# First full version: fused cross-attention and quantised gated feed-forward block, hand-synchronised on five engines

A Trainium2 kernel in raw Bass, reviewed for correctness before it was run.

## The reference

~~~python
import numpy as np
import jax
import jax.numpy as jnp
def _softmax(x, axis=-1):
    return jax.nn.softmax(x, axis=axis)
def _gelu(x):
    return jax.nn.gelu(x, approximate=True)
def _silu(x):
    return jax.nn.silu(x)
def _sigmoid(x):
    return jax.nn.sigmoid(x)
def _layernorm(x, axis=-1, eps=1e-05):
    m = jnp.mean(x, axis=axis, keepdims=True)
    v = jnp.var(x, axis=axis, keepdims=True)
    return (x - m) / jnp.sqrt(v + eps)
def _scatter_add(tgt, idx, src, axis=0):
    return tgt.at[idx].add(src)
def _segment_sum(src, seg, n):
    return jax.ops.segment_sum(src, seg, n)
kernel_name = 'mk_xattn_ffn_d1_seqx_r8_8ed88a'
def setup_inputs(seed: int=0):
    np.random.seed(seed)
    _w = jnp.asarray
    def _rec_inputs():
        import jax
        import jax.numpy as jnp
        _rk = jax.random.key(seed)
        x = 7.22e-05 + 1 * jax.random.normal(jax.random.fold_in(_rk, 1), (8, 56, 128), jnp.float32)
        _lenS = 56 - jax.random.randint(jax.random.fold_in(_rk, 7), (8,), 0, max(1, 56 // 4) + 1, jnp.int32)
        _lenS2 = 1500 - jax.random.randint(jax.random.fold_in(_rk, 8), (8,), 0, max(1, 1500 // 4) + 1, jnp.int32)
        _ctx_1024P = jax.random.normal(jax.random.fold_in(_rk, 11), (8, 16, 128), jnp.float32)
        _ctx_1024c = jax.random.dirichlet(jax.random.fold_in(_rk, 511), 0.3 * jnp.ones((16,), jnp.float32), (8, 1500))
        _ctx_1024t = jnp.einsum('bsk,bkd->bsd', _ctx_1024c, _ctx_1024P)
        _ctx_1024t = _ctx_1024t * jax.lax.rsqrt(jnp.mean(jnp.square(_ctx_1024t)) + 1e-12) * 0.953939
        ctx_1024 = 4.13588e-05 + 0.999923 * (_ctx_1024t + 0.3 * jax.random.normal(jax.random.fold_in(_rk, 611), (8, 1500, 128), jnp.float32))
        return (x, ctx_1024)
    x, ctx_1024 = _rec_inputs()
    def _L0_xattn_setup():
        import jax, jax.numpy as jnp
        import numpy as np
        DIM = 128
        HEADS = 16
        DIM_HEAD = 64
        SCALE = DIM_HEAD ** (-0.5)
        EPS = 1e-05
        def stable_layernorm(x, g):
            x = x / jax.lax.stop_gradient(jnp.max(x, axis=-1, keepdims=True))
            mean = jnp.mean(x, axis=-1, keepdims=True)
            var = jnp.mean(jnp.square(x - mean), axis=-1, keepdims=True)
            return (x - mean) * jax.lax.rsqrt(var + EPS) * g
        key = jax.random.key(seed)
        ks = jax.random.split(key, 6)
        b, n, m = (4, 256, 256)
        inner = HEADS * DIM_HEAD
        return {'x': jax.random.normal(ks[0], (b, n, DIM), jnp.float32), 'context': jax.random.normal(ks[1], (b, m, DIM), jnp.float32), 'Wq': jax.random.normal(ks[2], (DIM, inner), jnp.float32) * 0.02, 'Wkv': jax.random.normal(ks[3], (DIM, 2 * inner), jnp.float32) * 0.02, 'Wo': jax.random.normal(ks[4], (inner, DIM), jnp.float32) * 0.02, 'g_in': jnp.ones((DIM,), jnp.float32), 'g_out': jnp.ones((DIM,), jnp.float32), 'null_kv': jax.random.normal(ks[5], (2, DIM_HEAD), jnp.float32)}
    _L0_xattn_all = _L0_xattn_setup()
    _L0_xattn_in = {k: v for k, v in _L0_xattn_all.items() if k in ('Wq', 'Wkv', 'Wo', 'g_in', 'g_out', 'null_kv')}
    del _L0_xattn_all
    def _L0_ffn_setup():
        import jax, jax.numpy as jnp
        import numpy as np
        HIDDEN = 128
        INNER = 512
        def _weight_quant(w):
            scale = 1.0 / jnp.clip(jnp.mean(jnp.abs(w)), 1e-05)
            wq = jnp.clip(jnp.round(w * scale), -1.0, 1.0) / scale
            return w + jax.lax.stop_gradient(wq - w)
        def _act_quant(x):
            scale = 127.0 / jnp.clip(jnp.max(jnp.abs(x), axis=-1, keepdims=True), 1e-05)
            xq = jnp.clip(jnp.round(x * scale), -128.0, 127.0) / scale
            return x + jax.lax.stop_gradient(xq - x)
        def _bitlinear(x, w):
            return jnp.einsum('bsi,oi->bso', _act_quant(x), _weight_quant(w))
        key = jax.random.key(seed)
        k0, k1, k2, k3 = jax.random.split(key, 4)
        x = jax.random.normal(k0, (4, 256, HIDDEN), dtype=jnp.float32)
        w_gate = jax.random.normal(k1, (INNER, HIDDEN), dtype=jnp.float32) / np.sqrt(HIDDEN)
        w_up = jax.random.normal(k2, (INNER, HIDDEN), dtype=jnp.float32) / np.sqrt(HIDDEN)
        w_down = jax.random.normal(k3, (HIDDEN, INNER), dtype=jnp.float32) / np.sqrt(INNER)
        return {'x': x, 'w_gate': w_gate, 'w_up': w_up, 'w_down': w_down}
    _L0_ffn_all = _L0_ffn_setup()
    _L0_ffn_in = {k: v for k, v in _L0_ffn_all.items() if k in ('w_gate', 'w_up', 'w_down')}
    del _L0_ffn_all
    return {'x': x, 'ctx_1024': ctx_1024, 'L0_xattn_Wq': _L0_xattn_in['Wq'], 'L0_xattn_Wkv': _L0_xattn_in['Wkv'], 'L0_xattn_Wo': _L0_xattn_in['Wo'], 'L0_xattn_g_in': _L0_xattn_in['g_in'], 'L0_xattn_g_out': _L0_xattn_in['g_out'], 'L0_xattn_null_kv': _L0_xattn_in['null_kv'], 'L0_ffn_w_gate': _L0_ffn_in['w_gate'], 'L0_ffn_w_up': _L0_ffn_in['w_up'], 'L0_ffn_w_down': _L0_ffn_in['w_down']}
def reference(x, ctx_1024, L0_xattn_Wq, L0_xattn_Wkv, L0_xattn_Wo, L0_xattn_g_in, L0_xattn_g_out, L0_xattn_null_kv, L0_ffn_w_gate, L0_ffn_w_up, L0_ffn_w_down):
    import jax
    import jax.numpy as jnp
    def _L0_xattn_ref(x, context, Wq, Wkv, Wo, g_in, g_out, null_kv):
        import jax, jax.numpy as jnp
        import numpy as np
        DIM = 128
        HEADS = 16
        DIM_HEAD = 64
        SCALE = DIM_HEAD ** (-0.5)
        EPS = 1e-05
        def stable_layernorm(x, g):
            x = x / jax.lax.stop_gradient(jnp.max(x, axis=-1, keepdims=True))
            mean = jnp.mean(x, axis=-1, keepdims=True)
            var = jnp.mean(jnp.square(x - mean), axis=-1, keepdims=True)
            return (x - mean) * jax.lax.rsqrt(var + EPS) * g
        b, n, _ = x.shape
        x = stable_layernorm(x, g_in)
        q = x @ Wq
        kv = context @ Wkv
        k, v = jnp.split(kv, 2, axis=-1)
        def to_heads(t):
            return t.reshape(b, t.shape[1], HEADS, DIM_HEAD).transpose(0, 2, 1, 3)
        q, k, v = (to_heads(q), to_heads(k), to_heads(v))
        nk = jnp.broadcast_to(null_kv[0], (b, HEADS, 1, DIM_HEAD))
        nv = jnp.broadcast_to(null_kv[1], (b, HEADS, 1, DIM_HEAD))
        k = jnp.concatenate([nk, k], axis=2)
        v = jnp.concatenate([nv, v], axis=2)
        q = q * SCALE
        sim = jnp.einsum('bhid,bhjd->bhij', q, k)
        attn = jax.nn.softmax(sim.astype(jnp.float32), axis=-1).astype(sim.dtype)
        out = jnp.einsum('bhij,bhjd->bhid', attn, v)
        out = out.transpose(0, 2, 1, 3).reshape(b, n, HEADS * DIM_HEAD)
        out = out @ Wo
        return stable_layernorm(out, g_out)
    def _L0_ffn_ref(x, w_gate, w_up, w_down):
        import jax, jax.numpy as jnp
        import numpy as np
        HIDDEN = 128
        INNER = 512
        def _weight_quant(w):
            scale = 1.0 / jnp.clip(jnp.mean(jnp.abs(w)), 1e-05)
            wq = jnp.clip(jnp.round(w * scale), -1.0, 1.0) / scale
            return w + jax.lax.stop_gradient(wq - w)
        def _act_quant(x):
            scale = 127.0 / jnp.clip(jnp.max(jnp.abs(x), axis=-1, keepdims=True), 1e-05)
            xq = jnp.clip(jnp.round(x * scale), -128.0, 127.0) / scale
            return x + jax.lax.stop_gradient(xq - x)
        def _bitlinear(x, w):
            return jnp.einsum('bsi,oi->bso', _act_quant(x), _weight_quant(w))
        gate = jax.nn.silu(_bitlinear(x, w_gate))
        up = _bitlinear(x, w_up)
        return _bitlinear(gate * up, w_down)
    x = x + _L0_xattn_ref(_layernorm(x, axis=-1), ctx_1024, L0_xattn_Wq, L0_xattn_Wkv, L0_xattn_Wo, L0_xattn_g_in, L0_xattn_g_out, L0_xattn_null_kv)
    x = x + _L0_ffn_ref(_layernorm(x, axis=-1), L0_ffn_w_gate, L0_ffn_w_up, L0_ffn_w_down)
    return x
_drawn_inputs = setup_inputs
def setup_inputs(seed=0):
    import zlib
    import numpy as np
    out = dict(_drawn_inputs(seed))
    spreads = {'L0_xattn_g_in': (1.0, 0.6), 'L0_xattn_g_out': (1.0, 0.2)}
    factors = {'L0_xattn_Wq': 3.82, 'L0_xattn_null_kv': 8.0}
    for name, (base, spread) in spreads.items():
        noise = np.random.default_rng([zlib.crc32(name.encode()), seed]).standard_normal(out[name].shape)
        drawn = base * np.exp(spread * noise) if base else spread * noise
        out[name] = jnp.asarray(drawn.astype(out[name].dtype))
    for name, factor in factors.items():
        out[name] = (out[name] * factor).astype(out[name].dtype)
    return out
~~~

## The kernel

A first version; none has passed the check yet.

The kernel runs the whole layer for eight batches as one software pipeline. Keys and values are folded away: scores are (q·Wkᵀ)·ctxᵀ and outputs are (P·ctx)·Wv·Wo, with the large products done as three float32r passes over high and low halves. Tiles of 8 queries × 16 heads stream through scores, softmax, transpose and context product, while one spare PSUM bank serves preparation of the next batch and the output projection, norms and ternary feed-forward of the previous pair of batches. Groups 1 and 2 run in a hardware loop, and every dependency is a counted semaphore.

~~~python
from contextlib import ExitStack
import concourse.bass as bass
from concourse import mybir
ALU = mybir.AluOpType
ACT = mybir.ActivationFunctionType
AX = mybir.AxisListType
F32 = mybir.dt.float32
F32R = mybir.dt.float32r
BF16 = mybir.dt.bfloat16
P = 128
B, N, D = 8, 56, 128
M = 1500
H, DH = 16, 64
INNER = H * DH
FF = 512
PAIRS = H // 2
QT = P // H
TILES = N // QT
ROWS = TILES * P
CH, CR = 12, 125
BANK, BANKS = 500, 3
CB = CH // BANKS
NB = 2
GROUPS = B // NB
GR = NB * N
SLOTS = NB * TILES
TA = 4
CA = TA * P
CBW = ROWS - CA
EPS = 1e-5
ROUND = 1.5 * 2.0 ** 23
SCALE = DH ** -0.5
PREP = [(0, 0, "q"), (1, 0, "qk0"), (2, 0, "ct0"), (3, 0, "ct1"), (4, 0, "ct2"), (5, 0, "qk1")]
FINISH = [(6, 0, "u0"), (6, 1, "u1"), (7, 1, "o"), (9, 1, "xt"), (10, 1, "gate"), (11, 1, "up"),
          (12, 1, "ht"), (13, 1, "down")]
WEIGHTS = [(6, 1, "wsum"), (9, 1, "wgT"), (10, 1, "wuT"), (11, 1, "wdT"), (12, 1, "nvoT"), (13, 1, "nvo")]
START = ["wk0", "wk1", "ct0", "ct1", "ct2", "xT", "q", "qk0", "qk1"]
SPLIT = ("qk0", "qk1", "ct0", "ct1", "ct2")
SPLITS = len(SPLIT)
N_START = len(START)
N_FIRST = NB * len(PREP) + len(WEIGHTS)
N_MIDDLE = NB * len(PREP) + len(FINISH)
FINISH_OPS = 24
class Sides:
    def __init__(self, kind, g):
        self.n = self.split = self.prepared = 0
        self.base, self.split_base = 0, 0
        if kind == "first":
            self.base, self.split_base = N_START, SPLITS
        elif kind in ("middle", "last"):
            self.base = N_START + N_FIRST + N_MIDDLE * (g - 1)
            self.split_base = SPLITS * (NB * g + 1)
        elif kind == "end":
            self.base = N_START + N_FIRST + N_MIDDLE * (GROUPS - 1) - len(PREP)
        self.prepared_at = self.base
    def take(self, name):
        self.n += 1
        if name in SPLIT:
            self.split += 1
        if name == PREP[-1][2]:
            self.prepared_at = self.base + self.n
        return self.base + (self.n - 1), self.split_base + (self.split - 1)
def steps_at(kind, u, place):
    j, v = divmod(u, TILES)
    steps = [] if kind == "last" and j == NB - 1 else [(n, j) for s, p, n in PREP if (s, p) == (v, place)]
    return steps + [(n, 0) for s, p, n in (WEIGHTS if kind == "first" else FINISH) if (s, p) == (u, place)]
def wait(eng, semaphore, value):
    if isinstance(value, int) and value <= 0:
        return
    eng.wait_ge(semaphore, value)
def row(tensor, index):
    if isinstance(index, int):
        return tensor[0:GR, index, :]
    return tensor[0:GR, bass.ds(index, 1), :].rearrange("p a d -> p (a d)")
def build(nc, x, ctx, Wq, Wkv, Wo, g_in, g_out, null_kv, w_gate, w_up, w_down,
          identity, query_of, head_window, out):
    with ExitStack() as stack:
        def sb(name, shape, dt=F32):
            return stack.enter_context(nc.sbuf_tensor(name, shape, dt))
        def psum(name, shape, dt=F32):
            return stack.enter_context(nc.psum_tensor(name, shape, dt))
        def sem(name):
            return stack.enter_context(nc.semaphore(name))
        scores = psum("scores", [P, BANKS, 512])
        probsT = psum("probsT", [P, CH, P])
        attn = psum("attn", [P, 512])
        side = psum("side", [P, 512])
        side16 = side[:].bitcast(BF16)
        raw = sb("raw", [P, CH, D])
        ctx_hi = sb("ctx_hi", [P, 2, CH, D], F32R)
        ctx_lo = sb("ctx_lo", [P, 2, CH, D], F32R)
        ctxT_hi = sb("ctxT_hi", [P, 2, M], F32R)
        ctxT_lo = sb("ctxT_lo", [P, 2, M], F32R)
        qk_hi = sb("qk_hi", [P, 2, ROWS], F32R)
        qk_lo = sb("qk_lo", [P, 2, ROWS], F32R)
        qT = sb("qT", [P, 2, ROWS // 2])
        probs = sb("probs", [P, 2, M + 4])
        pT_hi = sb("pT_hi", [P, CH, ROWS], F32R)
        pT_lo = sb("pT_lo", [P, CH, ROWS], F32R)
        attnT = sb("attnT", [P, NB * ROWS])
        null_probs = sb("null_probs", [P, GROUPS * SLOTS])
        null_sel = sb("null_sel", [P, SLOTS, QT])
        wq = sb("wq", [P, INNER])
        wkT = sb("wkT", [P, PAIRS, D])
        wv = sb("wv", [P, INNER])
        wo = sb("wo", [P, PAIRS, D])
        ff_gate = sb("ff_gate", [P, FF], BF16)
        ff_up = sb("ff_up", [P, FF], BF16)
        ff_down = sb("ff_down", [P, FF], BF16)
        ff_q = sb("ff_q", [P, FF], BF16)
        work = sb("work", [P, 3 * FF])
        uT = work[:, 0:PAIRS * GR].rearrange("p (h n) -> p h n", h=PAIRS)
        hidden = work[0:GR, PAIRS * GR:PAIRS * GR + FF]
        ident = sb("ident", [P, P])
        ident16 = sb("ident16", [P, P], BF16)
        ones = sb("ones", [P, P])
        sel = sb("sel", [P, QT])
        null_v = sb("null_v", [P, 1])
        null_k = sb("null_k", [P, 1])
        nvo = sb("nvo", [P, D])
        gin = sb("gin", [P, 1])
        gout = sb("gout", [P, D])
        xin = sb("xin", [P, GROUPS, D])
        xnT = sb("xnT", [P, GROUPS * GR])
        xw = attnT[0:GR, 0:GROUPS * D].rearrange("p (g d) -> p g d", g=GROUPS)
        wk = attnT[:, GROUPS * D:GROUPS * D + INNER]
        window = attnT[:, GROUPS * D + INNER:GROUPS * D + INNER + 240].rearrange("p (a b) -> p a b", b=15)
        stats = sb("stats", [P, GROUPS, 6])
        mv = sb("mv", [P, GROUPS, 2])
        ve = sb("ve", [P, GROUPS])
        rstd = sb("rstd", [P, GROUPS])
        mxs = sb("mxs", [P, GROUPS])
        minus_half = sb("minus_half", [P, GROUPS])
        part_max = sb("part_max", [P, 2, 2])
        neg_max = sb("neg_max", [P, 2])
        part_sum = sb("part_sum", [P, 2, BANKS])
        row_sum = sb("row_sum", [P, 2])
        inv_sum = sb("inv_sum", [P, 2])
        wabs = sb("wabs", [P, 3])
        wmean = sb("wmean", [P, 3])
        wscale = sb("wscale", [P, 3])
        x2 = work[:, 0:D]
        hqT = work[:, D:3 * D].bitcast(BF16).rearrange("p (k n) -> p k n", n=P)
        yq = work[:, 3 * D:3 * D + D // 2].bitcast(BF16)
        yqT = work[:, 4 * D:4 * D + D // 2].bitcast(BF16)
        z = work[:, PAIRS * GR + FF:PAIRS * GR + FF + D]
        result = sb("result", [P, D])
        f = sb("f", [P, 16])
        x_loaded = sem("x_loaded")
        small_loaded = sem("small_loaded")
        wk_loaded = sem("wk_loaded")
        wq_loaded = sem("wq_loaded")
        late_loaded = sem("late_loaded")
        ctx_loaded = sem("ctx_loaded")
        constants_set = sem("constants_set")
        start_step = sem("start_step")
        xn_ready = sem("xn_ready")
        root_asked = sem("root_asked")
        root_done = sem("root_done")
        side_filled = sem("side_filled")
        side_drained = sem("side_drained")
        side_rounded = sem("side_rounded")
        side_tanh = sem("side_tanh")
        ctx_split = sem("ctx_split")
        scores_ready = sem("scores_ready")
        maxima_found = sem("maxima_found")
        neg_max_ready = sem("neg_max_ready")
        exp_done = sem("exp_done")
        sum_found = sem("sum_found")
        inv_ready = sem("inv_ready")
        probs_ready = sem("probs_ready")
        probsT_ready = sem("probsT_ready")
        pT_hi_ready = sem("pT_hi_ready")
        pT_lo_ready = sem("pT_lo_ready")
        attn_ready = sem("attn_ready")
        attn_drained = sem("attn_drained")
        finish_step = sem("finish_step")
        weights_step = sem("weights_step")
        weights_quantised = sem("weights_quantised")
        null_sel_ready = sem("null_sel_ready")
        rows_quantised = sem("rows_quantised")
        out_written = sem("out_written")
        x_rows = x.rearrange("b n d -> (b n) d")
        out_rows = out.rearrange("b n d -> (b n) d")
        ctx_v = ctx.rearrange("b (p c) d -> b p c d", c=CH)
        attn_by_head = attnT[:].rearrange("p (t e i h) -> p t e i h", e=2, i=QT, h=PAIRS)
        def by_head(a, par, e):
            return a[:, par, :].rearrange("p (t e i h) -> p e h t i", e=2, i=QT, h=PAIRS)[:, e]
        block = stack.enter_context(nc.Block())
        @block.sync
        def _(sp):
            sp.dma_start(xin[0:GR, :, :], x_rows.rearrange("(g p) d -> p g d", p=GR)).then_inc(x_loaded, 16)
            sp.dma_start(ident[:], identity).then_inc(small_loaded, 16)
            sp.dma_start(raw[0:CR, :, :], ctx_v[0]).then_inc(ctx_loaded, 16)
            sp.dma_start(wk, Wkv[:, 0:INNER]).then_inc(wk_loaded, 16)
            sp.dma_start(gin[:], g_in.rearrange("(d a) -> d a", a=1)).then_inc(small_loaded, 16)
            for e in range(2):
                sp.dma_start(null_k[e * DH:(e + 1) * DH, :], null_kv[0:1, :].rearrange("a d -> d a")
                             ).then_inc(small_loaded, 16)
            sp.dma_start(wq[:], Wq).then_inc(wq_loaded, 16)
            def load(batch):
                sp.wait_ge(ctx_split, 2 * batch)
                sp.wait_ge(side_rounded, SPLITS * (batch - 1) + SPLITS - 1)
                src = ctx_v[batch] if isinstance(batch, int) else \
                    ctx_v[bass.ds(batch, 1)].rearrange("a p c d -> p (a c) d")
                sp.dma_start(raw[0:CR, :, :], src).then_inc(ctx_loaded, 16)
            def store(group):
                n = N_START + N_FIRST + N_MIDDLE * (group + 1)
                if isinstance(group, int):
                    n = N_START + N_FIRST + N_MIDDLE * (GROUPS - 1) - len(PREP) + \
                        len(FINISH) * (group - (GROUPS - 2))
                sp.wait_ge(side_drained, n)
                dst = out_rows[GR * group:GR * group + GR, :] if isinstance(group, int) else \
                    out_rows[bass.ds(group * GR, GR), :]
                sp.dma_start(dst, result[0:GR, :]).then_inc(out_written, 16)
            load(1)
            for e in range(2):
                sp.dma_start(null_v[e * DH:(e + 1) * DH, :], null_kv[1:2, :].rearrange("a d -> d a")
                             ).then_inc(late_loaded, 16)
            sp.dma_start(sel[:], query_of).then_inc(late_loaded, 16)
            sp.dma_start(window, head_window).then_inc(late_loaded, 16)
            sp.dma_start(gout[0:GR, :], g_out.rearrange("(a d) -> a d", a=1).broadcast_to((GR, D))
                         ).then_inc(late_loaded, 16)
            sp.dma_start(work[:, 0:FF].rearrange("p (b d) -> p b d", d=D),
                         w_gate.rearrange("(b p) d -> p b d", p=P)).then_inc(late_loaded, 16)
            sp.dma_start(work[:, FF:2 * FF].rearrange("p (b d) -> p b d", d=D),
                         w_up.rearrange("(b p) d -> p b d", p=P)).then_inc(late_loaded, 16)
            sp.dma_start(work[:, 2 * FF:3 * FF], w_down).then_inc(late_loaded, 16)
            sp.dma_start(wv[:], Wkv[:, INNER:2 * INNER]).then_inc(late_loaded, 16)
            sp.dma_start(wo[:], Wo.rearrange("(h p) d -> p h d", p=P)).then_inc(late_loaded, 16)
            load(2)
            with sp.Fori(1, GROUPS - 1) as g:
                load(NB * g + 1)
                load(NB * g + 2)
                store(g - 1)
            load(B - 1)
            store(GROUPS - 2)
            store(GROUPS - 1)
            sp.wait_ge(out_written, 16 * GROUPS)
        LATE = 16 * 10
        @block.gpsimd
        def _(pool):
            def root(cols, count):
                pool.wait_ge(root_asked, count)
                pool.tensor_tensor(rstd[0:GR, 0:cols], ve[0:GR, 0:cols], minus_half[0:GR, 0:cols],
                                   ALU.pow).then_inc(root_done, 1)
            def split_low(batch, par):
                pool.wait_ge(ctx_split, 2 * batch + 1)
                pool.tensor_tensor(ctx_lo[0:CR, par, :, :], raw[0:CR, :, :], ctx_hi[0:CR, par, :, :].bitcast(F32),
                                   ALU.subtract).then_inc(ctx_split, 1)
            def normalise(g, u):
                s, par = SLOTS * g + u, u % 2
                pool.wait_ge(inv_ready, s + 1)
                inv = inv_sum[:, par:par + 1]
                null_out = null_probs[:, s:s + 1] if isinstance(s, int) else null_probs[:, bass.ds(s, 1)]
                pool.tensor_tensor(null_out, probs[:, par, M:M + 1], inv, ALU.mult).then_inc(probs_ready, 1)
                pool.tensor_scalar(probs[:, par, 0:M], probs[:, par, 0:M], inv, 1.0, ALU.mult, ALU.mult
                                   ).then_inc(probs_ready, 1)
            def group(kind, g):
                for u in range(SLOTS):
                    j, v = divmod(u, TILES)
                    normalise(g, u)
                    if v == TILES - 1 and not (kind == "last" and j == NB - 1):
                        split_low(NB * g + j + 1, (j + 1) % 2)
                    if kind != "first" and u in (7, 8):
                        root(1, 2 + 2 * (g - 1) + (u - 7) + 1)
            pool.memset(minus_half[:], -0.5).then_inc(constants_set, 1)
            pool.memset(ones[:], 1.0).then_inc(constants_set, 1)
            pool.wait_ge(constants_set, 2)
            root(GROUPS, 1)
            root(GROUPS, 2)
            split_low(0, 0)
            group("first", 0)
            with pool.Fori(1, GROUPS - 1) as g:
                group("middle", g)
            group("last", GROUPS - 1)
            root(1, 2 + 2 * (GROUPS - 1) + 1)
            root(1, 2 + 2 * (GROUPS - 1) + 2)
        @block.scalar
        def _(act):
            def high_part(g, u):
                s = SLOTS * g + u - 2
                v, b = (u - 2) % TILES, NB * g + (u - 2) // TILES
                act.wait_ge(probsT_ready, s + 1)
                wait(act, attn_ready, 2 * (b - 1) + (1 if v < TA else 2))
                nc.scalar.copy(pT_hi[0:CR, :, v * P:(v + 1) * P], probsT[0:CR, :, :]).then_inc(pT_hi_ready, 1)
            def exps(g, u):
                s, par = SLOTS * g + u, u % 2
                act.wait_ge(neg_max_ready, s + 1)
                for k in range(BANKS):
                    n = BANK + (k == BANKS - 1)
                    nc.scalar.activation(probs[:, par, k * BANK:k * BANK + n], scores[:, k, 0:n], ACT.Exp,
                                         bias=neg_max[:, par:par + 1],
                                         accum_out=part_sum[:, par, k:k + 1]).then_inc(exp_done, 1)
            def side_step(name, sides, g, par):
                n, r = sides.take(name)
                if name in ("o", "wsum", "nvoT", "nvo", "up", "down", "xT"):
                    return
                act.wait_ge(side_filled, n + 1)
                if name in ("wk0", "wk1"):
                    k = int(name[2])
                    nc.scalar.copy(wkT[:, 4 * k:4 * k + 4, :].rearrange("p h d -> p (h d)"), side[:]
                                   ).then_inc(side_drained, 1)
                elif name in ("ct0", "ct1", "ct2"):
                    k = int(name[2])
                    nc.scalar.copy(ctxT_hi[:, par, k * BANK:(k + 1) * BANK], side[:, 0:BANK]
                                   ).then_inc(side_rounded, 1)
                elif name in ("qk0", "qk1"):
                    nc.scalar.copy(by_head(qk_hi, par, int(name[2])),
                                   side[:, 0:ROWS // 2].rearrange("p (h t i) -> p h t i", h=PAIRS, i=QT)
                                   ).then_inc(side_rounded, 1)
                elif name == "q":
                    nc.scalar.activation(qT[:, par, :].rearrange("p (i h) -> p h i", h=PAIRS),
                                         side[:, 0:ROWS // 2].rearrange("p (h i) -> p h i", h=PAIRS),
                                         ACT.Copy, scale=SCALE).then_inc(side_drained, 1)
                elif name in ("u0", "u1"):
                    k = int(name[1])
                    nc.scalar.copy(uT[:, 4 * k:4 * k + 4, :], side[:, 0:4 * GR].rearrange("p (h n) -> p h n", h=4)
                                   ).then_inc(side_drained, 1)
                elif name == "xt":
                    nc.scalar.copy(yqT[:, 0:GR], side16[:, 0:GR]).then_inc(side_drained, 1)
                elif name == "gate":
                    nc.scalar.activation(hidden, side[0:GR, :], ACT.Tanh, scale=f[0:GR, 4:5]).then_inc(side_tanh, 1)
                elif name == "ht":
                    nc.scalar.copy(hqT[:, :, 0:GR], side16[:, 0:FF].rearrange("p (k n) -> p k n", n=P)[:, :, 0:GR]
                                   ).then_inc(side_drained, 1)
                elif name in ("wgT", "wuT", "wdT"):
                    dst = {"wgT": ff_gate, "wuT": ff_up, "wdT": ff_down}[name]
                    nc.scalar.copy(dst[:], side16[:, 0:FF]).then_inc(side_drained, 1)
            def drain_attn(g, u):
                j, v = divmod(u, TILES)
                b = NB * g + j - 1
                second = v == 5
                act.wait_ge(attn_ready, 2 * b + 1 + second)
                base = ROWS * ((j + 1) % 2)
                lo, hi = (CA, ROWS) if second else (0, CA)
                nc.scalar.copy(attnT[:, base + lo:base + hi], attn[:, 0:hi - lo]).then_inc(attn_drained, 1)
            def group(kind, g):
                sides = Sides(kind, g)
                for u in range(SLOTS):
                    j, v = divmod(u, TILES)
                    if kind != "first" or u >= 2:
                        high_part(g, u)
                    exps(g, u)
                    for name, j_ in steps_at(kind, u, 0):
                        side_step(name, sides, g, (j + 1) % 2)
                    if v in (1, 5) and (kind != "first" or j == 1):
                        drain_attn(g, u)
                    for name, j_ in steps_at(kind, u, 1):
                        side_step(name, sides, g, (j + 1) % 2)
            sides = Sides("start", 0)
            for name in START:
                side_step(name, sides, 0, 0)
            group("first", 0)
            with act.Fori(1, GROUPS - 1) as g:
                group("middle", g)
            group("last", GROUPS - 1)
            for u in (SLOTS, SLOTS + 1):
                high_part(GROUPS - 1, u)
            drain_attn(GROUPS - 1, SLOTS + 1)
            drain_attn(GROUPS - 1, SLOTS + 5)
            sides = Sides("end", GROUPS)
            for _, _, name in FINISH:
                side_step(name, sides, GROUPS, 0)
        @block.vector
        def _(dve):
            def max_rows(g, u):
                s, par = SLOTS * g + u, u % 2
                dve.wait_ge(scores_ready, 2 * s + 1)
                dve.tensor_reduce(part_max[:, par, 0:1], scores[:, 0:2, 0:BANK], AX.XY, ALU.max
                                  ).then_inc(maxima_found, 1)
                dve.wait_ge(scores_ready, 2 * s + 2)
                dve.tensor_reduce(part_max[:, par, 1:2], scores[:, 2, 0:BANK + 1], AX.X, ALU.max
                                  ).then_inc(maxima_found, 1)
                dve.wait_ge(maxima_found, 2 * s + 2)
                dve.tensor_reduce(neg_max[:, par:par + 1], part_max[:, par, :], AX.X, ALU.max, negate=True
                                  ).then_inc(neg_max_ready, 1)
            def invert_sums(g, u):
                s, par = SLOTS * g + u, u % 2
                dve.wait_ge(exp_done, BANKS * (s + 1))
                dve.tensor_reduce(row_sum[:, par:par + 1], part_sum[:, par, :], AX.X, ALU.add).then_inc(sum_found, 1)
                dve.wait_ge(sum_found, s + 1)
                dve.reciprocal(inv_sum[:, par:par + 1], row_sum[:, par:par + 1]).then_inc(inv_ready, 1)
            def low_part(g, u):
                s, v = SLOTS * g + u - 2, (u - 2) % TILES
                dve.wait_ge(pT_hi_ready, s + 1)
                cols = slice(v * P, (v + 1) * P)
                dve.tensor_tensor(pT_lo[0:CR, :, cols], probsT[0:CR, :, :], pT_hi[0:CR, :, cols].bitcast(F32),
                                  ALU.subtract).then_inc(pT_lo_ready, 1)
            def split_high(batch, par):
                dve.wait_ge(ctx_loaded, 16 * (batch + 1))
                wait(dve, attn_ready, 2 * (batch - 1))
                dve.tensor_copy(ctx_hi[0:CR, par, :, :], raw[0:CR, :, :]).then_inc(ctx_split, 1)
            fin = [0, 0]
            def chain(ins):
                fin[1] += 1
                ins.then_inc(finish_step, 1)
                dve.wait_ge(finish_step, FINISH_OPS * fin[0] + fin[1])
            def moments(src):
                chain(dve.bn_stats(stats[0:GR, 0, :], src))
                dve.memset(f[0:GR, 15:16], 0.0)
                chain(dve.bn_aggr(f[0:GR, 0:2], stats[0:GR, 0, :]))
                dve.tensor_scalar(ve[0:GR, 0:1], f[0:GR, 1:2], EPS, None, ALU.add).then_inc(root_asked, 1)
            def quantiser(src, f_max):
                m = f[0:GR, f_max:f_max + 1]
                chain(dve.tensor_reduce(f[0:GR, 2:3], src, AX.X, ALU.max, apply_absolute_value=True))
                chain(dve.tensor_scalar(m, f[0:GR, 2:3], EPS, None, ALU.max))
                chain(dve.reciprocal(f[0:GR, 2:3], m))
                chain(dve.tensor_scalar(f[0:GR, 3:4], f[0:GR, 2:3], 127.0, None, ALU.mult))
            def finish_norm_out(sides_n):
                o = side[0:GR, 0:D]
                chain(dve.tensor_reduce(f[0:GR, 2:3], o, AX.X, ALU.max))
                chain(dve.reciprocal(f[0:GR, 3:4], f[0:GR, 2:3]))
                dve.tensor_scalar(z[0:GR, :], o, f[0:GR, 3:4], None, ALU.mult).then_inc(side_drained, 1)
                dve.wait_ge(side_drained, sides_n + 1)
                moments(z[0:GR, :])
            def finish_residual(grp):
                dve.wait_ge(root_done, 2 + 2 * grp + 1)
                chain(dve.tensor_scalar(z[0:GR, :], z[0:GR, :], f[0:GR, 0:1], rstd[0:GR, 0:1],
                                        ALU.subtract, ALU.mult))
                chain(dve.tensor_tensor(z[0:GR, :], z[0:GR, :], gout[0:GR, :], ALU.mult))
                chain(dve.tensor_tensor(x2[0:GR, :], z[0:GR, :], row(xin, grp), ALU.add))
                moments(x2[0:GR, :])
            def finish_quantise(grp):
                dve.wait_ge(root_done, 2 + 2 * grp + 2)
                chain(dve.tensor_scalar(z[0:GR, :], x2[0:GR, :], f[0:GR, 0:1], rstd[0:GR, 0:1],
                                        ALU.subtract, ALU.mult))
                quantiser(z[0:GR, :], 6)
                chain(dve.tensor_scalar(f[0:GR, 7:8], f[0:GR, 6:7], 1.0 / 127.0, None, ALU.mult))
                chain(dve.tensor_scalar(f[0:GR, 4:5], wmean[0:GR, 0:1], f[0:GR, 7:8], 0.5, ALU.mult, ALU.mult))
                chain(dve.tensor_scalar(f[0:GR, 5:6], wmean[0:GR, 1:2], f[0:GR, 7:8], f[0:GR, 4:5],
                                        ALU.mult, ALU.mult))
                chain(dve.tensor_scalar(z[0:GR, :], z[0:GR, :], f[0:GR, 3:4], ROUND, ALU.mult, ALU.add))
                dve.tensor_scalar(yq[0:GR, :], z[0:GR, :], ROUND, None, ALU.subtract).then_inc(rows_quantised, 1)
            def side_step(name, sides, g, par):
                n, r = sides.take(name)
                grp = g - 1
                if name in SPLIT:
                    dve.wait_ge(side_rounded, r + 1)
                    if name[0] == "c":
                        k = int(name[2])
                        cols = slice(k * BANK, (k + 1) * BANK)
                        dve.tensor_tensor(ctxT_lo[:, par, cols], side[:, 0:BANK],
                                          ctxT_hi[:, par, cols].bitcast(F32), ALU.subtract).then_inc(side_drained, 1)
                    else:
                        e = int(name[2])
                        dve.tensor_tensor(by_head(qk_lo, par, e),
                                          side[:, 0:ROWS // 2].rearrange("p (h t i) -> p h t i", h=PAIRS, i=QT),
                                          by_head(qk_hi, par, e).bitcast(F32), ALU.subtract).then_inc(side_drained, 1)
                elif name == "xT":
                    dve.wait_ge(side_filled, n + 1)
                    dve.tensor_scalar(xnT[:], side[:, 0:GROUPS * GR], gin[:, 0:1], None, ALU.mult
                                      ).then_inc(side_drained, 1)
                elif name == "wsum":
                    dve.wait_ge(side_filled, n + 1)
                    dve.tensor_scalar(wmean[:], side[:, 0:3], 1.0 / (FF * D), EPS, ALU.mult, ALU.max
                                      ).then_inc(side_drained, 1)
                    dve.wait_ge(side_drained, n + 1)
                    dve.reciprocal(wscale[:], wmean[:]).then_inc(weights_step, 1)
                    quantise_weights(0, None)
                elif name in ("wgT", "wuT"):
                    dve.wait_ge(side_filled, n + 1)
                    quantise_weights(1 if name == "wgT" else 2, n)
                elif name in ("nvoT", "nvo"):
                    dve.wait_ge(side_filled, n + 1)
                    dve.tensor_copy(nvo[:], side[:, 0:D]).then_inc(side_drained, 1)
                elif name == "u0":
                    dve.wait_ge(probs_ready, 2 * SLOTS * g)
                    cols = null_probs[:, SLOTS * grp:SLOTS * g] if isinstance(grp, int) else \
                        null_probs[:, bass.ds(grp * SLOTS, SLOTS)]
                    dve.tensor_tensor(null_sel[:], cols.unsqueeze(2).broadcast_to((P, SLOTS, QT)),
                                      sel[:].unsqueeze(1).broadcast_to((P, SLOTS, QT)), ALU.mult
                                      ).then_inc(null_sel_ready, 1)
                elif name == "o":
                    fin[0], fin[1] = grp, 0
                    dve.wait_ge(side_filled, n + 1)
                    finish_norm_out(n)
                elif name == "gate":
                    dve.wait_ge(side_tanh, grp + 1)
                    dve.scalar_tensor_tensor(hidden, hidden, 1.0, side[0:GR, :], ALU.add, ALU.mult
                                             ).then_inc(side_drained, 1)
                elif name == "up":
                    dve.wait_ge(side_filled, n + 1)
                    dve.scalar_tensor_tensor(hidden, hidden, f[0:GR, 5:6], side[0:GR, :], ALU.mult, ALU.mult
                                             ).then_inc(side_drained, 1)
                    dve.wait_ge(side_drained, n + 1)
                    quantiser(hidden, 6)
                    chain(dve.tensor_scalar(f[0:GR, 8:9], wmean[0:GR, 2:3], f[0:GR, 6:7], 1.0 / 127.0,
                                            ALU.mult, ALU.mult))
                    chain(dve.tensor_scalar(hidden, hidden, f[0:GR, 3:4], ROUND, ALU.mult, ALU.add))
                    dve.tensor_scalar(ff_q[0:GR, :], hidden, ROUND, None, ALU.subtract).then_inc(rows_quantised, 1)
                elif name == "down":
                    dve.wait_ge(side_filled, n + 1)
                    wait(dve, out_written, 16 * grp)
                    dve.scalar_tensor_tensor(result[0:GR, :], side[0:GR, 0:D], f[0:GR, 8:9], x2[0:GR, :],
                                             ALU.mult, ALU.add).then_inc(side_drained, 1)
            wst = [1]
            def weights_chain(ins):
                wst[0] += 1
                ins.then_inc(weights_step, 1)
            def sum_weights():
                dve.wait_ge(late_loaded, LATE)
                for k in range(3):
                    dve.tensor_reduce(wabs[:, k:k + 1], work[:, k * FF:(k + 1) * FF], AX.X, ALU.add,
                                      apply_absolute_value=True).then_inc(weights_quantised, 1)
                dve.tensor_scalar(window, window, null_v[:, 0:1], None, ALU.mult).then_inc(weights_quantised, 1)
            def quantise_weights(k, n):
                w = work[:, k * FF:(k + 1) * FF]
                dve.wait_ge(weights_step, 1)
                weights_chain(dve.tensor_scalar(w, w, wscale[:, k:k + 1], ROUND, ALU.mult, ALU.add))
                dve.wait_ge(weights_step, wst[0])
                weights_chain(dve.tensor_scalar(w, w, ROUND, 1.0, ALU.subtract, ALU.min))
                dve.wait_ge(weights_step, wst[0])
                dve.tensor_scalar(ff_q[:], w, -1.0, None, ALU.max).then_inc(weights_quantised, 1)
            def group(kind, g):
                sides = Sides(kind, g)
                for u in range(SLOTS):
                    j, v = divmod(u, TILES)
                    max_rows(g, u)
                    if kind != "first" or u >= 2:
                        low_part(g, u)
                    invert_sums(g, u)
                    if kind != "first" and u == 8:
                        finish_residual(g - 1)
                    if kind != "first" and u == 9:
                        finish_quantise(g - 1)
                    for name, _ in steps_at(kind, u, 0):
                        side_step(name, sides, g, (j + 1) % 2)
                    if v == TILES - 1 and not (kind == "last" and j == NB - 1):
                        split_high(NB * g + j + 1, (j + 1) % 2)
                    if kind == "first" and u == 5:
                        sum_weights()
                    for name, _ in steps_at(kind, u, 1):
                        side_step(name, sides, g, (j + 1) % 2)
            steps = [0]
            def start_chain(instructions):
                for ins in instructions:
                    steps[0] += 1
                    ins.then_inc(start_step, 1)
                dve.wait_ge(start_step, steps[0])
            def start_moments(src):
                start_chain([dve.bn_stats(stats[0:GR, k, :], src[0:GR, k, :]) for k in range(GROUPS)])
                start_chain([dve.bn_aggr(mv[0:GR, k, :], stats[0:GR, k, :]) for k in range(GROUPS)])
                dve.tensor_scalar(ve[0:GR, :], mv[0:GR, :, 1], EPS, None, ALU.add).then_inc(root_asked, 1)
            dve.wait_ge(x_loaded, 16)
            start_moments(xin)
            dve.wait_ge(root_done, 1)
            start_chain([dve.tensor_scalar(xw[:, k, :], xin[0:GR, k, :], mv[0:GR, k, 0:1], rstd[0:GR, k:k + 1],
                                           ALU.subtract, ALU.mult) for k in range(GROUPS)])
            start_chain([dve.tensor_reduce(mxs[0:GR, :], xw, AX.X, ALU.max)])
            start_chain([dve.reciprocal(ve[0:GR, :], mxs[0:GR, :])])
            start_chain([dve.tensor_scalar(xw[:, k, :], xw[:, k, :], ve[0:GR, k:k + 1], None, ALU.mult)
                         for k in range(GROUPS)])
            start_moments(xw)
            dve.wait_ge(root_done, 2)
            for k in range(GROUPS):
                dve.tensor_scalar(xw[:, k, :], xw[:, k, :], mv[0:GR, k, 0:1], rstd[0:GR, k:k + 1],
                                  ALU.subtract, ALU.mult).then_inc(xn_ready, 1)
            dve.wait_ge(small_loaded, 16 * 4)
            dve.tensor_copy(ident16[:], ident[:]).then_inc(xn_ready, 1)
            sides = Sides("start", 0)
            for name in START:
                side_step(name, sides, 0, 0)
            split_high(0, 0)
            group("first", 0)
            with dve.Fori(1, GROUPS - 1) as g:
                group("middle", g)
            group("last", GROUPS - 1)
            for u in (SLOTS, SLOTS + 1):
                low_part(GROUPS - 1, u)
            sides = Sides("end", GROUPS)
            for _, _, name in FINISH:
                if name == "xt":
                    finish_residual(GROUPS - 1)
                    finish_quantise(GROUPS - 1)
                side_step(name, sides, GROUPS, 0)
            assert fin[1] == FINISH_OPS, fin[1]
        @block.tensor
        def _(pe):
            def three_passes(out_ap, high, low, m_high, m_low, start, stop):
                nc.tensor.matmul(out_ap, high, m_high, start=start, stop=False)
                nc.tensor.matmul(out_ap, high, m_low, start=False, stop=False)
                return nc.tensor.matmul(out_ap, low, m_high, start=False, stop=stop)
            def score_rows(g, u, prepared_at):
                j, v = divmod(u, TILES)
                s, par = SLOTS * g + u, j % 2
                if v == 0:
                    pe.wait_ge(side_drained, prepared_at)
                cols = slice(v * P, (v + 1) * P)
                for k in range(BANKS):
                    wait(pe, exp_done, BANKS * (s - 1) + k + 1)
                    keys = slice(k * BANK, (k + 1) * BANK)
                    last = three_passes(scores[:, k, 0:BANK], qk_hi[:, par, cols], qk_lo[:, par, cols],
                                        ctxT_hi[:, par, keys], ctxT_lo[:, par, keys], True, True)
                    if k == BANKS - 1:
                        for e in range(2):
                            half = slice(e * DH, (e + 1) * DH)
                            last = nc.tensor.matmul(scores[half, k, BANK:BANK + 1], qT[half, par, v * DH:(v + 1) * DH],
                                                    null_k[half, :], start=True, stop=True)
                    if k > 0:
                        last.then_inc(scores_ready, 1)
            def transpose_probs(g, u):
                s, par = SLOTS * g + u - 2, u % 2
                pe.wait_ge(probs_ready, 2 * (s + 1))
                wait(pe, pT_lo_ready, s)
                for c in range(CH):
                    last = nc.tensor.transpose(probsT[0:CR, c, :], probs[:, par, c * CR:(c + 1) * CR], ident[:])
                last.then_inc(probsT_ready, 1)
            def probs_by_ctx(g, u):
                j, v = divmod(u, TILES)
                if v == TILES - 1:
                    b, jb, first, part, parts = NB * g + j, j, True, 0, 3
                elif v < 2:
                    b, jb, first, part, parts = NB * g + j - 1, j - 1, True, v + 1, 3
                else:
                    b, jb, first, part, parts = NB * g + j - 1, j - 1, False, v - 2, 4
                par = jb % 2
                lo, hi = (0, CA) if first else (CA, ROWS)
                if part == 0:
                    pe.wait_ge(pT_lo_ready, SLOTS * g + TILES * (j - (not first)) + (TA if first else TILES))
                    wait(pe, attn_drained, 2 * b + (not first))
                    pe.wait_ge(ctx_split, 2 * (b + 1))
                per = CH // parts
                for c in range(part * per, (part + 1) * per):
                    pairs = ((ctx_hi, pT_hi), (ctx_lo, pT_hi), (ctx_hi, pT_lo))
                    for i, (w, m) in enumerate(pairs):
                        last = nc.tensor.matmul(attn[:, 0:hi - lo], w[0:CR, par, c, :], m[0:CR, c, lo:hi],
                                                start=(c == 0 and i == 0), stop=(c == CH - 1 and i == 2))
                if part == parts - 1:
                    last.then_inc(attn_ready, 1)
            def side_step(name, sides, g, j):
                n, _ = sides.take(name)
                wait(pe, side_drained, n)
                par = (j + 1) % 2 if g is not None else 0
                if name in ("wk0", "wk1"):
                    pe.wait_ge(wk_loaded, 16)
                    if name == "wk0":
                        pe.wait_ge(small_loaded, 16 * 4)
                    for h in range(4):
                        k = 4 * int(name[2]) + h
                        last = nc.tensor.transpose(side[:, h * P:(h + 1) * P], wk[:, k * P:(k + 1) * P], ident[:])
                elif name in ("ct0", "ct1", "ct2"):
                    batch = 0 if g is None else NB * g + j + 1
                    pe.wait_ge(ctx_loaded, 16 * (batch + 1))
                    for i in range(CB):
                        c = CB * int(name[2]) + i
                        last = nc.tensor.transpose(side[:, i * CR:(i + 1) * CR], raw[0:CR, c, :], ident[0:CR, 0:CR])
                elif name == "xT":
                    pe.wait_ge(xn_ready, GROUPS + 1)
                    for k in range(GROUPS):
                        last = nc.tensor.transpose(side[:, k * GR:(k + 1) * GR], xw[:, k, :], ident[0:GR, 0:GR])
                elif name == "q":
                    if g is None:
                        pe.wait_ge(wq_loaded, 16)
                        rows = xnT[:, 0:N]
                    else:
                        at = (NB * g + j + 1) * N
                        rows = xnT[:, at:at + N] if isinstance(at, int) else xnT[:, bass.ds(at, N)]
                    for h in range(PAIRS):
                        last = nc.tensor.matmul(side[:, h * N:(h + 1) * N], wq[:, h * P:(h + 1) * P], rows,
                                                start=True, stop=True)
                elif name in ("qk0", "qk1"):
                    e = int(name[2])
                    half = slice(e * DH, (e + 1) * DH)
                    q_by_head = qT[half, par, :].rearrange("p (i h) -> p i h", h=PAIRS)
                    for h in range(PAIRS):
                        last = nc.tensor.matmul(side[:, h * N:(h + 1) * N], wkT[half, h, :], q_by_head[:, :, h],
                                                start=True, stop=True)
                elif name in ("u0", "u1"):
                    k = int(name[1])
                    if k == 0:
                        pe.wait_ge(attn_drained, 2 * NB * g)
                    for h in range(4 * k, 4 * k + 4):
                        for e in range(2):
                            last = nc.tensor.matmul(
                                side[e * DH:(e + 1) * DH, (h % 4) * GR:(h % 4 + 1) * GR],
                                wv[:, h * P + e * DH:h * P + (e + 1) * DH], attn_by_head[:, :, e, :, h],
                                start=True, stop=True)
                elif name == "o":
                    pe.wait_ge(null_sel_ready, g)
                    nc.tensor.matmul(side[0:GR, 0:D], null_sel[:].rearrange("p s i -> p (s i)"), nvo[:],
                                     start=True, stop=False)
                    for h in range(PAIRS):
                        last = nc.tensor.matmul(side[0:GR, 0:D], uT[:, h, :], wo[:, h, :],
                                                start=False, stop=(h == PAIRS - 1))
                elif name == "xt":
                    pe.wait_ge(rows_quantised, 2 * g - 1)
                    last = nc.tensor.transpose(side16[:, 0:GR], yq[0:GR, :], ident16[0:GR, 0:GR])
                elif name in ("gate", "up"):
                    w = ff_gate if name == "gate" else ff_up
                    last = nc.tensor.matmul(side[0:GR, :], yqT[:, 0:GR], w[:], start=True, stop=True)
                elif name == "ht":
                    pe.wait_ge(rows_quantised, 2 * g)
                    for k in range(FF // P):
                        last = nc.tensor.transpose(side16[:, k * P:k * P + GR], ff_q[0:GR, k * P:(k + 1) * P],
                                                   ident16[0:GR, 0:GR])
                elif name == "down":
                    for k in range(FF // P):
                        last = nc.tensor.matmul(side[0:GR, 0:D], hqT[:, k, 0:GR], ff_down[:, k * P:(k + 1) * P],
                                                start=(k == 0), stop=(k == FF // P - 1))
                elif name == "wsum":
                    pe.wait_ge(weights_quantised, 4)
                    last = nc.tensor.matmul(side[:, 0:3], ones[:], wabs[:], start=True, stop=True)
                elif name in ("wgT", "wuT", "wdT"):
                    pe.wait_ge(weights_quantised, 5 + ("wgT", "wuT", "wdT").index(name))
                    for k in range(FF // P):
                        last = nc.tensor.transpose(side16[:, k * P:(k + 1) * P], ff_q[:, k * P:(k + 1) * P],
                                                   ident16[:])
                elif name == "nvoT":
                    for h in range(PAIRS):
                        last = nc.tensor.matmul(side[:, 0:P], wo[:, h, :],
                                                window[:, :, PAIRS - 1 - h:2 * PAIRS - 1 - h],
                                                start=(h == 0), stop=(h == PAIRS - 1))
                elif name == "nvo":
                    last = nc.tensor.transpose(side[:, 0:D], nvo[:], ident[:])
                last.then_inc(side_filled, 1)
            def group(kind, g):
                sides = Sides(kind, g)
                for u in range(SLOTS):
                    j, v = divmod(u, TILES)
                    score_rows(g, u, sides.prepared_at)
                    if kind != "first" or u >= 2:
                        transpose_probs(g, u)
                    for name, _ in steps_at(kind, u, 0):
                        side_step(name, sides, g, j)
                    if kind != "first" or u >= TILES - 1:
                        probs_by_ctx(g, u)
                    for name, _ in steps_at(kind, u, 1):
                        side_step(name, sides, g, j)
            sides = Sides("start", 0)
            for name in START:
                side_step(name, sides, None, 0)
            pe.wait_ge(constants_set, 2)
            group("first", 0)
            with pe.Fori(1, GROUPS - 1) as g:
                group("middle", g)
            group("last", GROUPS - 1)
            for u in range(SLOTS, SLOTS + TILES - 1):
                if u < SLOTS + 2:
                    transpose_probs(GROUPS - 1, u)
                probs_by_ctx(GROUPS - 1, u)
            sides = Sides("end", GROUPS)
            for _, _, name in FINISH:
                side_step(name, sides, GROUPS, 0)
_INS = ["x", "ctx_1024", "L0_xattn_Wq", "L0_xattn_Wkv", "L0_xattn_Wo", "L0_xattn_g_in", "L0_xattn_g_out",
        "L0_xattn_null_kv", "L0_ffn_w_gate", "L0_ffn_w_up", "L0_ffn_w_down"]
def kernel(**inputs):
    import numpy as _np
    import concourse.bacc as _bacc
    from concourse import mybir as _mybir
    from concourse.bass_utils import run_bass_kernel_spmd as _run
    nc = _bacc.Bacc("TRN2", target_bir_lowering=False, num_devices=1)
    arrays = {n: _np.ascontiguousarray(inputs[n]) for n in _INS}
    r = _np.arange(P)
    arrays["identity"] = _np.eye(P, dtype=_np.float32)
    arrays["query_of"] = (((r % DH) // PAIRS)[:, None] == _np.arange(QT)[None, :]).astype(_np.float32)
    window = _np.zeros((P, 2, QT, 15), _np.float32)
    window[0:DH, 0, :, PAIRS - 1] = 1.0
    window[DH:P, 1, :, PAIRS - 1] = 1.0
    arrays["head_window"] = window.reshape(P, 16, 15)
    args = [nc.dram_tensor(f"in_{n}_dram", a.shape, _mybir.dt.from_np(a.dtype), kind="ExternalInput").ap()
            for n, a in arrays.items()]
    out = nc.dram_tensor("out_0_dram", (B, N, D), _mybir.dt.float32, kind="ExternalOutput").ap()
    build(nc, *args, out)
    got = _run(nc, [{f"in_{n}_dram": a for n, a in arrays.items()}], core_ids=[0])
    return got.results[0]["out_0_dram"]
~~~

## The check

The check is the build for the chip, then a run in the instruction-level simulator with its race detector on. The run must end, and the outputs must be finite and agree with the reference within bounds. The ways it can end:

A. it passes
B. a data race: two accesses to the same memory (SBUF, PSUM or DRAM) that nothing orders, a PSUM bank conflict among them
C. a semaphore race: a wait that different increments can meet, or an increment or clear that is not ordered with a wait and can change what the wait sees
D. deadlock or hang: instructions wait on each other for ever, whether the build finds the cycle, the simulator stops, or the run times out
E. NaN or inf turns up in an output or on the way
F. wrong values: finite, but they differ from the reference by more than the check allows
G. a read of memory that was never written or still holds another tile's data, or an access out of bounds
H. the build refuses the kernel: no space, an operand or instruction that the hardware rules do not allow, or a check of the builder such as low-precision accumulation
I. the chip stops the program with an error

## The review, before the run

**Side bank.** This one bank carries most of the small work.
- PE fills after `wait(pe, side_drained, n)`. Each step has exactly one `side_filled` and one `side_drained` increment, from ACT or DVE.
- Totals are START 9, first group 12+6=18, middle 20, last 14, end 8. `store(2)` waits for 27+60−6=81 and `store(3)` for 89, which match.
- In split steps DVE waits for `side_rounded`, so ACT and DVE never read the bank together. `gate` uses `side_tanh` the same way.

**Scores.** PE rewrites bank k after `BANKS * (s - 1) + k + 1` exps. DVE's maxima precede `neg_max_ready`, hence those exps. The null column's `start=True` clears written-bits only after the bank's accumulation has ended. The Trainium skill's PSUM page says that clears bits, not data.

**probs and probsT.** `exps(u)` follows `high_part(u)`, whose `probsT_ready` shows that PE has read slot s−2 from the same half. PE rewrites probsT only after `pT_lo_ready` ≥ s.

**pT and attn.**
- Tile v of batch b waits for `attn_ready` ≥ 2(b−1)+1 for v<4, otherwise +2. These match the 0:512 and 512:896 halves.
- The attn bank restarts after `attn_drained` ≥ 2b or 2b+1.
- The tail runs u=14..19 and needs 56 low parts, and `u0` after it needs 16 drains. Both totals are reached.

**Context loads.** `load(batch)` needs `ctx_split` ≥ 2·batch and `side_rounded` ≥ 5(batch−1)+4. In PREP order (qk0, ct0, ct1, ct2) the fourth round is ct2, so every reader of raw has finished. One load is in flight at a time. Ten late DMAs give 160 and four small ones give 64; both are waited for in full.

**Aliases.**
- attnT holds xw 0:512, wk 512:1536 and window 1536:1776. Drains overwrite 0:512 at u=8, 512:896 at u=12, and the window only in group 1 at u=5, after `nvoT` in group 0 at u=12.
- In work, x2, hqT, yq and yqT lie over uT but are written after `o` is filled. hidden (896:1408) and z (1408:1536) are clear of uT. The next `u0` cannot fill before `down` has drained.

**Waiting cycles.** Pool's roots at u=7 and 8 wait on DVE steps of the same slot that come after `invert_sums`. PE's `xt` at u=9 waits for `finish_quantise`, which needs only exps(9) and Pool's root. The `down` wait of 16·grp is met by a store issued a group earlier. No cycle was found.

**DVE reads after its own writes.** The finish chain counts 4+5+9+6=24, equal to `FINISH_OPS`. `weights_step` and `start_step` cover two other chains. The uncounted memset of f[15] has no reader.

**Layouts.** Rows are (t e i h) in `by_head`, the null-score columns, `query_of`, the window trick and `attn_by_head`. Context column c·125+p equals row p·12+c on both sides. ctxT, pT and the residual rows agree with this.

**Numerics.** Integer activations times ternary weights are exact in bf16 with fp32 sums. tanh(g/2) with f4 and f5 reproduces silu(g)·up. Rare rounding flips each cost one quantum.

**Uninitialised reads.** Partitions stay at 0:125 and 0:112 where data stops, and probs reads end at column 1500.

**Least trust: SBUF space.** The tensors sum to about 212,512 bytes per partition with 32-byte rounding. The Trainium skill's SBUF page leaves about 208 KiB (212,992). That is a margin of a few hundred bytes, and coarser rounding would break it. Next are the three-dimensional moving operands against two-dimensional outputs in `u0` and `nvoT`: counts agree (14·8=112, 16·8=128), but a strict shape check could object.

Chances: A 0.60, B 0.08, C 0.03, D 0.04, E 0.02, F 0.08, G 0.03, H 0.11, I 0.01.
Forecast: A

## The result

The version passed the check.

## Why

The build accepted the kernel, and the simulated run ended with no race reported and outputs within bounds. No earlier try and no run with a part left out is shown. The reasons below come from tracing the code, and each "slip" is not run.

**The probs and probsT ring.** `probs` has two halves, indexed `u % 2`, and is consumed two slots later. On ACT, `high_part(g, u)` comes before `exps(g, u)`. Its `act.wait_ge(probsT_ready, s + 1)`, with s two slots back, shows that PE has read the half about to be overwritten. PE in turn had waited `probs_ready, 2 * (s + 1)`, so Pool's reads of `inv_sum` and of the null column are over too. Swapping the two ACT calls would have let Exp write a half that PE may still be reading.

**pT_hi and pT_lo.** These are single-buffered, yet batch b's tiles overwrite batch b−1's. The wait `2 * (b - 1) + (1 if v < TA else 2)` splits at tile 4, exactly where `CA` = 512 splits the columns. PE finishes the first half at v = 1 and ACT writes tile 0 at v = 2. PE finishes the second half at v = 5 and tile 4 is written at v = 6. `low_part` has no `attn_ready` wait; it inherits one through `pT_hi_ready`. Using 1 for all seven tiles would not by itself unorder tiles 4 to 6 here: on ACT, `drain_attn` at v = 5 already waits for `attn_ready` 2(b − 1) + 2 before `high_part` at v = 6.

**raw and ctx_split.** DVE and Pool both increment `ctx_split`. Their increments cannot swap: `split_low` waits for `ctx_split` 2·batch + 1, `split_high` for a batch needs its load, and the load waits for `ctx_split` 2·batch, which includes the previous batch's low half. The `side_rounded` wait covers PE's transposes of `raw` too. In the prepared batches the fourth rounding is `ct2`; in `START` it is `qk0`, which comes after `ct2`.

**The side bank.** PE waits for `side_drained` n before step n, and each step is filled and drained once. Bases are 9, 27, 47, 67 and 81, ending at 89. The last group prepares only one batch, hence `- len(PREP)` in `Sides` and `store`. Without it the end steps would wait for drains that never come.

**attnT reuse.** `u0` and `u1` read all of attnT at u = 6. The first overwrite is the drain at u = 8, which waits for an `attn_ready` that PE raises later in its own order. Moving `u1` behind that matmul would have broken this.

**Written-bits in scores.** The null column opens a new group in bank 2 only after the three passes there have ended. The Trainium skill's page "PSUM — Partial Sum Buffer" says such a start clears bits and leaves data, so the 500 sums survive.

**DVE's own chains.** Each dependent step waits on a count. Per group the sum is 4 + 5 + 9 + 6 = 24, and `assert fin[1] == FINISH_OPS, fin[1]` checks it at build time.

**Space and numerics.** PSUM uses 3 + 3 + 1 + 1 = 8 banks. SBUF sums to 212,208 bytes unrounded, and the build took it. Dropping only the low-times-low product stayed within bounds.

The evidence does not settle the error margin, how many bytes were left, or which waits other than the `attn_ready` one in `high_part` are redundant.

## On a chip

The pass does not show that Exp and Tanh on silicon are as close as in the simulator, and a small shift can flip a value at the rounding steps with `ROUND`. The chip's precision on the float32r high/low passes and the run time are also open; nothing shown bears on them.

## The review in hindsight

The forecast was right. What decided it was working the counters out in numbers instead of judging them by shape: the side-step totals with `store(2)` at 81 and `store(3)` at 89, the two-valued `attn_ready` wait against the 512:896 split, and the 24 chained finish steps. Placing the listed aliases in `attnT` and `work` by column range, or by the slot or step of their overwrite, closed that reuse of memory.

Two steps were thinner than the rest. The `raw` argument gives only the PREP order, in which the fourth rounding is `ct2`; for batch 0 the order is that of `START`, where the fourth is `qk0`. The conclusion holds there because `ct2` comes earlier. The review also did not say why two engines may share `ctx_split`; the load's wait on 2·batch, with `split_low`'s wait on 2·batch + 1, is what keeps their increments in order.

The place given least trust, SBUF space, was a fair doubt: the sum leaves a few hundred bytes under the limit, and only the build could confirm it. The second doubt, the three-dimensional moving operands in `u0` and `nvoT`, was likewise settled by the build.

## What to carry to other kernels

In a pipeline synchronised by hand, write the running total of each semaphore per phase, including the first, last and tail phases that do fewer steps, and compare each wait with it. When a buffer is refilled in pieces, check that the wait's threshold changes at the same tile at which the reader's range changes. When two engines increment one semaphore and a wait counts only part of their increments, find the dependency that fixes the order of their increments. Where a writer has no wait of its own, follow the chain through the semaphore it does wait on.
